# A change to a kernel

A Trainium2 kernel in raw Bass. Each change is traced through the code before it is run; then its result is given, and at the end why.

## The inputs

From the reference program:

~~~python
kernel_name = 'mk_xattn_ffn_d1_seqx_r4_5bc9c3'
~~~

The reference program's inputs, by name, type and shape:

~~~text
x: float32 [4, 512, 512]
ctx_2048: float32 [4, 512, 512]
L0_ffn_W1: float32 [2048, 512]
L0_ffn_W2: float32 [512, 2048]
L0_ffn_W3: float32 [2048, 512]
~~~

## The kernel

This version passes the check below. Parts that the changes do not touch are left out, as marked.

~~~python
from contextlib import ExitStack, contextmanager
import concourse.bass as bass
from concourse import mybir
F32 = mybir.dt.float32
F16 = mybir.dt.float16
I32 = mybir.dt.int32
ALU = mybir.AluOpType
ACT = mybir.ActivationFunctionType
AX_X = mybir.AxisListType.X
RMAX = bass.bass_isa.ReduceOp.max
P = 128
FP8_MAX = 448.0
ACT_EPS, W_EPS, LN_EPS = 1e-4, 1e-6, 1e-5
EXPONENT = 0x7F800000
ONE = 1 << 23
ROUNDER = 1.5 * 2.0 ** 20
LEAST_NORMAL = 2.0 ** -6
Z_SCALE = 2.0 ** 11
class Count:
    def __init__(self):
        self.base, self.n = 0, 0
    def next(self):
        self.n += 1
        return self.base + self.n
    @contextmanager
    def loop(self, index, trips, each):
        base, n = self.base, self.n
        self.base, self.n = base + index * each + n, 0
# ... lines 29 to 31 left out
def cols(t, start, n):
    return t[:, bass.ds(start, n)]
def blocks(ap):
    return ap.rearrange("p (k n) -> p k n", n=P)
def xattn_ffn(nc, x, ctx_w, w1, w2, w3, eye32_in, eye16_in, had_in, out):
    NB, S, D = x.shape
    H = w1.shape[0]
    KC = D // P
    TI = S // P
    HC = H // P
    assert D == 512 and S == 512 and KC == 4 and TI == 4 and HC == 16 and NB >= 3
    SLOTS = 4
    AHEAD = 5
    Q_FROM = 4
    NQ = 2 * TI
    W2_PER_CHUNK = 4
    G_FROM = 11
    PRODUCTS_AT = (4, 5, 7, 8)
    TURN_AT = 2
    UNIT_AT = (1, 2, 4, 5, 9, 10, 12, 13)
    x_rows = x.rearrange("b s d -> (b s) d")
    ctx_rows = ctx_w.rearrange("b s d -> (b s) d")
    out_rows = out.rearrange("b s d -> (b s) d")
    with ExitStack() as stack:
        def sb(name, shape, dt):
            return stack.enter_context(nc.sbuf_tensor(name, shape, dt))
        def sem(name):
            return stack.enter_context(nc.semaphore(name))
# ... lines 60 to 86 left out
        mv2 = sb("mv2", [P, TI, 2], F32)
        rs1 = sb("rs1", [P, TI], F32)
        rs2 = sb("rs2", [P, TI], F32)
# ... lines 90 to 111 left out
        ps_g = stack.enter_context(nc.psum_tensor("ps_g", [P, 2, 512], F32))
        ps_u = stack.enter_context(nc.psum_tensor("ps_u", [P, 2, 512], F32))
        ps_d = stack.enter_context(nc.psum_tensor("ps_d", [P, 2, 512], F32))
        ps_x = stack.enter_context(nc.psum_tensor("ps_x", [P, 2, 512], F32))
# ... lines 116 to 143 left out
        q_stored = sem("q_stored")
# ... lines 145 to 159 left out
        root_done = sem("root_done")
# ... lines 161 to 163 left out
        def alone(eng):
            eng.wait_ge(const_in, 48)
        def par(b):
            return b % 2
        def x_tile(b, i):
            return cols(x_sb, (par(b) * TI + i) * D, D)
        def d_bank(i):
            return ps_d[:].rearrange("p k n -> p (k n)")[:, bass.ds(i % 2 * 512, 512)]
        def gate_steps(eng, j0, j1, body, counter=None, each=0):
            trips = (j1 - j0) // 2
            if trips > 1:
                with eng.Fori(0, trips) as r, (counter or Count()).loop(r, trips, 2 * each):
                    for k in range(2):
                        body(j0 + k + r * 2, (j0 + k) % 2, k + r * 2)
            for j in range(j0 + 2 * trips if trips > 1 else j0, j1):
                body(j, j % 2, j - j0)
        def root_event(b, i):
            if isinstance(b, int) and b == 0:
                return 0 if i is None else 1
            return (b - 1) * (TI + 1) + 2 + (0 if i is None else i + 1)
        block = stack.enter_context(nc.Block())
        @block.sync
        def _(sp):
            def load_batch(b):
                for i in range(TI):
                    if not (isinstance(b, int) and b == 0):
                        sp.wait_ge(ctx_read, b * TI + i + 1 - TI)
                        alone(sp)
                        sp.wait_ge(ctx_in[i], b * 16)
# ... lines 193 to 203 left out
            def store_batch(b):
                for i in range(TI):
                    sp.wait_ge(out_ready, b * TI + (i + 1) + 2)
                    sp.dma_start(out_rows[bass.ds(b * S + i * P, P), :], x_tile(b, i)).then_inc(y_out[i], 16)
            def load_w2(dc, hq, wait):
                if wait:
                    sp.wait_ge(w2_turned, dc * 4 + hq - SLOTS + 1)
                    sp.wait_ge(sq_done, dc * 4 + hq - SLOTS + 1)
                sp.dma_start(ring[:, hq, :], w2[bass.ds(dc * P, P), hq * 512:(hq + 1) * 512]).then_inc(w_in[hq], 16)
            def load_w13(j, k, wait):
                for w, src in enumerate((w1, w3)):
                    slot = 2 * k + w
                    if wait:
                        sp.wait_ge(w13_turned, j * 2 + w - SLOTS + 1)
                    sp.dma_start(ring[:, slot, :], src[bass.ds(j * P, P), :]).then_inc(w_in[slot], 16)
            load_batch(0)
# ... lines 220 to 227 left out
            for j in range(2):
                for w in range(2):
                    sp.wait_ge(w2_turned, 4 * KC - SLOTS + 2 * j + w + 1)
                    sp.wait_ge(sq_done, 4 * KC - SLOTS + 2 * j + w + 1)
                load_w13(j, j, False)
            load_batch(1)
# ... lines 234 to 244 left out
        def _(pe):
            def turn_w2(t, hq):
                pe.wait_ge(w_in[hq], t // 4 * 16 + 16)
                if t > 0:
                    pe.wait_ge(w2_staged, t)
                for k in range(4):
                    last = nc.tensor.transpose(ps_d[:, 0, k * P:(k + 1) * P],
                                               ring[:, hq, k * P:(k + 1) * P], eye32[:])
                last.then_inc(w2_turned, 1)
            def mix_w2(t):
                pe.wait_ge(w2_staged, t + 1)
                if t > 0:
                    pe.wait_ge(w2_stored, t)
                nc.tensor.matmul(ps_d[:, 1, :], had[:], stage[:, t % 2, :],
                                 start=True, stop=True).then_inc(w2_mixed, 1)
            def turn_w13(j, k, first=False):
                for w in range(2):
                    pe.wait_ge(w_scaled, j * 2 + w + 1)
                    if first:
                        pe.wait_ge(w2_stored, HC)
                    else:
                        pe.wait_ge(w13_lo_done, j * 2 + (w - 1))
                    for c in range(KC):
                        last = nc.tensor.transpose(ps_d[:, w, c * P:(c + 1) * P],
                                                   ring[:, 2 * k + w, c * P:(c + 1) * P], eye32[:])
                    last.then_inc(w13_turned, 1)
            def turn_q(b, u, k, free):
                pe.wait_ge(q_done, b * NQ + u + 1)
                if free is not None:
                    pe.wait_ge(*free)
                for c in range(KC):
                    last = nc.tensor.transpose(ps_x[:, k, 0:D // 2].bitcast(F16)[:, c * P:(c + 1) * P],
                                               qb[:, k, c * P:(c + 1) * P], eye16[:])
                last.then_inc(q_turned, 1)
            def block_product(b, i, kb, bank):
                nc.tensor.matmul(bank, qt_x[:, kb, bass.ds(i * P, P)], qt_ctx[:, kb, :],
                                 start=True, stop=True).then_inc(g_ready, 1)
            def turn_z(b, i, free):
                pe.wait_ge(zlo_done, b * TI + i + 1)
                if free is not None:
                    pe.wait_ge(*free)
                for s in range(2):
                    for c in range(KC):
                        last = nc.tensor.transpose(ps_x[:, s, 0:D // 2].bitcast(F16)[:, c * P:(c + 1) * P],
                                                   z_hl[:, s, c * P:(c + 1) * P], eye16[:])
                last.then_inc(z_turned, 1)
            def project(bank, w, j, done):
                n = 0
                for c in range(KC):
                    for wt, zt in ((w13_hi, zt_hi), (w13_hi, zt_lo), (w13_lo, zt_hi)):
                        last = nc.tensor.matmul(bank, wt[:, w, c, bass.ds(j * P, P)], zt[:, c, :],
                                                start=n == 0, stop=n == 3 * KC - 1)
                        n += 1
                last.then_inc(done, 1)
            def gate_phase(b, weights, following):
                pe.wait_ge(zt_stored, b * TI + TI)
                alone(pe)
                def chunk(j, k, prep, unit, product):
                    pe.wait_ge(silu_done, b * HC + j + 1)
                    project(ps_g[:, k, :], 0, j, gate_ready)
                    if product is not None:
                        n, bank = product
                        pe.wait_ge(q_stored, (b + 1) * NQ + NQ - 1 + bank)
                        pe.wait_ge(g_used, (b + 1) * TI * KC + n - 1)
                        block_product(b + 1, 0, n, ps_x[:, bank, :])
                    pe.wait_ge(hid_done, b * HC + j + 1)
                    project(ps_u[:, k, :], 1, j, up_ready)
                    if unit is not None:
                        turn_q(b + 1, unit, k, (q_stored, (b + 1) * NQ + unit - 1))
                    if prep:
                        turn_w13(j + AHEAD, (k + AHEAD) % 2)
                f = following
                gate_steps(pe, 0, Q_FROM, lambda j, k, n: chunk(j, k, weights, None, None))
                gate_steps(pe, Q_FROM, G_FROM, lambda j, k, n: chunk(j, k, weights, n if f else None, None))
                if f:
                    chunk(G_FROM, G_FROM % 2, False, NQ - 1, (0, 0))
                    gate_steps(pe, G_FROM + 1, G_FROM + KC,
                               lambda j, k, n: chunk(j, k, False, None, (n + 1, (k + 1) % 2)))
                    chunk(HC - 1, (HC - 1) % 2, False, None, None)
                else:
                    gate_steps(pe, G_FROM, HC, lambda j, k, n: chunk(j, k, False, None, None))
            def down_phase(b, first, following):
                if first:
                    pe.wait_ge(w13_lo_done, 2 * HC)
                def tile(i, last_tile):
                    pe.wait_ge(out_ready, b * TI + i + 1)
                    n = 0
                    for c in range(HC):
                        pe.wait_ge(hlo_done, b * HC + (c + 1) + 2)
                        if first:
                            pe.wait_ge(w2_lo_done, c + 1)
                        for ht, s in ((h_hi, 0), (h_hi, 1), (h_lo, 0)):
                            last = nc.tensor.matmul(d_bank(i), ht[:, bass.ds(i * P + c * S, P)], w2r[:, c, s, :],
                                                    start=n == 0, stop=n == 3 * HC - 1)
                            n += 1
                        if following and c == TURN_AT:
                            turn_z(b + 1, i, None)
                        if following and not last_tile and c in PRODUCTS_AT:
                            kb = PRODUCTS_AT.index(c)
                            g = (b + 1) * TI * KC + i * KC + (KC + kb)
                            if kb < 2:
                                pe.wait_ge(zt_stored, (b + 1) * TI + i + 1)
                            else:
                                pe.wait_ge(g_used, g - 1)
                            block_product(b + 1, i + 1, kb, ps_x[:, kb % 2, :])
                    last.then_inc(down_ready, 1)
                with pe.Fori(0, TI - 1) as i:
                    tile(i, False)
                tile(TI - 1, True)
            pe.wait_ge(const_in, 48)
            for t in range(HC):
                turn_w2(t, t % 4)
                if t:
                    mix_w2(t - 1)
                if t in UNIT_AT:
                    u = UNIT_AT.index(t)
                    turn_q(0, u, u % 2, (q_stored, u - 1) if u >= 2 else None)
            mix_w2(HC - 1)
            pe.wait_ge(q_stored, NQ)
            def first_products(i):
                for kb in range(KC):
                    g = i * KC + kb
                    if g >= 4:
                        pe.wait_ge(g_used, g - 3)
                    block_product(0, i, kb, (ps_g if kb < 2 else ps_u)[:, kb % 2, :])
            first_products(0)
            for i in range(1, TI):
                first_products(i)
                turn_w13(i - 1, (i - 1) % 2, first=i == 1)
            for i in range(TI):
                turn_z(0, i, (zt_stored, i) if i else None)
            for j in range(TI - 1, AHEAD):
                turn_w13(j, j % 2)
            pe.wait_ge(g_used, TI * KC)
            gate_phase(0, True, True)
            down_phase(0, True, True)
            with pe.Fori(1, NB - 1) as b:
                gate_phase(b, False, True)
                down_phase(b, False, True)
            gate_phase(NB - 1, False, False)
            down_phase(NB - 1, False, False)
        @block.scalar
        def _(act):
            def store_q(b, u, k, dst, i):
                act.wait_ge(q_turned, b * NQ + u + 1)
                nc.scalar.copy(dst[:, :, bass.ds(i * P, P)],
                               blocks(ps_x[:, k, 0:D // 2].bitcast(F16))).then_inc(q_stored, 1)
            def split_w13(j):
                for w in range(2):
                    act.wait_ge(w13_turned, j * 2 + w + 1)
                    nc.scalar.copy(w13_hi[:, w, :, bass.ds(j * P, P)], blocks(ps_d[:, w, :])).then_inc(w13_hi_done, 1)
            def norm_w13(j, k):
                for w in range(2):
                    slot = 2 * k + w
                    act.wait_ge(w_in[slot], (KC + 1) * 16 + (j - k) * 8)
                    act.wait_ge(sq_done, j * 2 + (w + HC))
                    nc.scalar.activation(junk[:], ring[:, slot, :], ACT.Square,
                                         accum_out=cols(sq13, j * 2 + w, 1)).then_inc(sq_done, 1)
            def scale_w13(j, k):
                act.wait_ge(sc13_done, j + 1)
                for w in range(2):
                    tile = ring[:, 2 * k + w, :]
                    nc.scalar.mul(tile, tile, cols(sc13, j * 2 + w, 1)).then_inc(w_scaled, 1)
            def z_high(b, i, k):
                act.wait_ge(zn_done, b * TI + i + 1)
                if not (isinstance(b, int) and b == 0 and isinstance(i, int) and i == 0):
                    act.wait_ge(z_turned, b * TI + i)
                nc.scalar.mul(z_hl[:, 0, :], zb[:, k, :], Z_SCALE).then_inc(zhi_done, 1)
            def store_z(b, i):
                act.wait_ge(z_turned, b * TI + i + 1)
                for s, dst in enumerate((zt_hi, zt_lo)):
                    last = nc.scalar.copy(dst[:, :, bass.ds(i * P, P)], blocks(ps_x[:, s, 0:D // 2].bitcast(F16)))
                last.then_inc(zt_stored, 1)
            def gate_phase(b, weights, following):
                def chunk(j, k, prep, q):
                    s = (k + AHEAD + 1) % 2
                    act.wait_ge(gate_ready, b * HC + j + 1)
                    act.wait_ge(hlo_done, b * HC + j + 1)
                    nc.scalar.activation(hid[:, k, :], ps_g[:, k, :], ACT.Silu,
                                         scale=cols(silu_sc, j, 1)).then_inc(silu_done, 1)
                    if prep > 1:
                        norm_w13(j + (AHEAD + 1), s)
                    if following and isinstance(j, int) and j == HC - 1:
                        z_high(b + 1, 0, 0)
                    act.wait_ge(hid_done, b * HC + (j + 1) + 2)
                    nc.scalar.copy(cols(h_hi, j * S, S), hid[:, k, :]).then_inc(hhi_done, 1)
                    if q is not None:
                        u, dst, i = q
                        store_q(b + 1, u, k, dst, i)
                    if prep:
                        split_w13(j + AHEAD)
                    if prep > 1:
                        scale_w13(j + (AHEAD + 1), s)
                def w2_high(c, slot):
                    act.wait_ge(w2_scaled, c + 1)
                    nc.scalar.copy(w2r[:].rearrange("p c s n -> p (c s n)")[:, bass.ds(c * 2 * D, D)],
                                   ring[:, slot, :]).then_inc(w2_hi_done, 1)
                both, one = (2, 1) if weights else (0, 0)
                f = following
                def q_of(n):
                    return (n, qt_ctx, n) if f else None
                def q_of_x(n):
                    return (n + TI, qt_x, n) if f else None
                gate_steps(act, 0, Q_FROM, lambda j, k, n: chunk(j, k, both, None))
                gate_steps(act, Q_FROM, Q_FROM + TI, lambda j, k, n: chunk(j, k, both, q_of(n)))
                gate_steps(act, Q_FROM + TI, G_FROM - 1, lambda j, k, n: chunk(j, k, both, q_of_x(n)))
                chunk(G_FROM - 1, (G_FROM - 1) % 2, one, q_of_x(TI - 2))
                def product_chunk(j, k, n, q=None):
                    chunk(j, k, False, q)
                    if weights:
                        for c in range(W2_PER_CHUNK):
                            w2_high(n * W2_PER_CHUNK + c, c % SLOTS)
                product_chunk(G_FROM, G_FROM % 2, 0, q_of_x(TI - 1))
                gate_steps(act, G_FROM + 1, HC - 1, lambda j, k, n: product_chunk(j, k, n + 1))
                chunk(HC - 1, (HC - 1) % 2, False, None)
            def down_phase(b):
                with act.Fori(0, TI - 1) as i:
                    store_z(b + 1, i)
                    z_high(b + 1, i + 1, 0)
                store_z(b + 1, TI - 1)
            for t in range(HC):
                dc, hq = t // 4, t % 4
                act.wait_ge(w_in[hq], dc * 16 + 16)
                if t:
                    act.wait_ge(sq_done, t)
                nc.scalar.activation(junk[:], ring[:, hq, :], ACT.Square,
                                     accum_out=sq2[:, t:t + 1]).then_inc(sq_done, 1)
                act.wait_ge(w2_turned, t + 1)
                if t >= 2:
                    act.wait_ge(w2_mixed, t - 1)
                nc.scalar.copy(stage[:, t % 2, :], ps_d[:, 0, :]).then_inc(w2_staged, 1)
                if t:
                    s = t - 1
                    act.wait_ge(w2_mixed, s + 1)
                    nc.scalar.copy(w2_f32c[:, 4 * (s % 4):4 * (s % 4) + 4, (s // 4) * P:(s // 4 + 1) * P],
                                   blocks(ps_d[:, 1, :])).then_inc(w2_stored, 1)
                if t in UNIT_AT:
                    u = UNIT_AT.index(t)
                    store_q(0, u, u % 2, qt_ctx if u < TI else qt_x, u % TI)
            act.wait_ge(w2_mixed, HC)
            nc.scalar.copy(w2_f32c[:, HC - 4:HC, (KC - 1) * P:KC * P], blocks(ps_d[:, 1, :])).then_inc(w2_stored, 1)
            norm_w13(0, 0)
            def first_w13(j):
                scale_w13(j, j % 2)
                norm_w13(j + 1, (j + 1) % 2)
                split_w13(j)
            for j in range(TI - 1):
                first_w13(j)
            for i in range(TI):
                z_high(0, i, i % 2)
                store_z(0, i)
            for j in range(TI - 1, AHEAD):
                first_w13(j)
            scale_w13(AHEAD, AHEAD % 2)
            gate_phase(0, True, True)
            down_phase(0)
            with act.Fori(1, NB - 1) as b:
                gate_phase(b, False, True)
                down_phase(b)
            gate_phase(NB - 1, False, False)
        @block.gpsimd
        def _(pool):
            step = Count()
            def block_max(event, start, n):
                pool.wait_ge(camax_done, event + 1)
                alone(pool)
                nc.gpsimd.partition_all_reduce(cols(cmax, start, n), cols(camax, start, n), P, RMAX).then_inc(cmax_done, 1)
            def round_tile(b, u, k):
                pool.wait_ge(v_done, b * NQ + u + 1)
                nc.gpsimd.tensor_tensor(zb[:, k, :], zb[:, k, :], mb[:, k, :], ALU.add).then_inc(pool_step, 1)
                if not (isinstance(b, int) and b == 0 and u < 2):
                    pool.wait_ge(q_turned, b * NQ + u - 1)
                pool.wait_ge(pool_step, step.next())
                nc.gpsimd.tensor_tensor(qb[:, k, :], zb[:, k, :], mb[:, k, :], ALU.subtract).then_inc(q_done, 1)
            def butterfly(dc, n):
                stride, op = 1 << (n // 2), (ALU.add, ALU.subtract)[n % 2]
                a = w2_f32c[:, :, dc * P:(dc + 1) * P]
                src, dst = (a, fly[:]) if n // 2 % 2 == 0 else (fly[:], a)
                sv = src.rearrange("p (a t r) d -> p a t r d", t=2, r=stride)
                dv = dst.rearrange("p (a t r) d -> p a t r d", t=2, r=stride)
                if n == 0:
                    pool.wait_ge(w2_stored, 4 * dc + 4)
                    if dc:
                        pool.wait_ge(fly_done, dc)
                elif n % 2 == 0:
                    pool.wait_ge(pool_step, step.base + step.n)
                if stride == 1:
                    o, x0, x1 = dv[:, :, n % 2, 0, :], sv[:, :, 0, 0, :], sv[:, :, 1, 0, :]
                elif stride == 8:
                    o, x0, x1 = dv[:, 0, n % 2, :, :], sv[:, 0, 0, :, :], sv[:, 0, 1, :, :]
                else:
                    o, x0, x1 = dv[:, :, n % 2, :, :], sv[:, :, 0, :, :], sv[:, :, 1, :, :]
                last = nc.gpsimd.tensor_tensor(o, x0, x1, op)
                if n < 7:
                    last.then_inc(pool_step, 1)
                    step.next()
                else:
                    last.then_inc(fly_done, 1)
            def w2_scale(c):
                if c == 0:
                    pool.wait_ge(fly_done, KC)
                if c >= SLOTS:
                    pool.wait_ge(w2_lo_done, c - SLOTS + 1)
                nc.gpsimd.tensor_tensor(ring[:, c % SLOTS, :], cols(w2_f32, c * D, D),
                                        cols(rowmul, c, 1).broadcast_to([P, D]), ALU.mult).then_inc(w2_scaled, 1)
            def inverse_root(event, root):
                pool.wait_ge(var_done, event + 1)
                n = root.shape[1]
                nc.gpsimd.tensor_tensor(root, ve[:, 0:n], half[:, 0:n], ALU.pow).then_inc(root_done, 1)
            nc.gpsimd.memset(half[:], -0.5).then_inc(pool_step, 1)
            pool.wait_ge(pool_step, step.next())
            block_max(0, 0, KC)
            for i in range(1, TI):
                block_max(i, i * KC, KC)
                round_tile(0, i - 1, (i - 1) % 2)
            inverse_root(root_event(0, None), rs1[:])
            for u in range(TI - 1, NQ):
                round_tile(0, u, u % 2)
            for dc in range(2):
                for n in range(8):
                    butterfly(dc, n)
            inverse_root(root_event(0, 0), rs2[:])
            for n in range(8):
                butterfly(2, n)
            block_max(TI, 0, TI * KC)
            for n in range(8):
                butterfly(3, n)
            inverse_root(root_event(1, None), rs1[:])
            for u in range(NQ):
                round_tile(1, u, u % 2)
            pool.wait_ge(peaks_done, 1)
            nc.gpsimd.partition_all_reduce(gpeaks[:], peaks[:], P, RMAX).then_inc(gpeaks_done, 1)
            pool.wait_ge(rowmul_done, 1)
            pool.wait_ge(w13_turned, 2 * HC)
            for c in range(HC):
                w2_scale(c)
            for i in range(TI):
                inverse_root(root_event(1, i), rs2[:, 0:1])
            with pool.Fori(2, NB) as b:
                block_max(b + (TI - 1), 0, TI * KC)
                inverse_root(root_event(b, None), rs1[:])
                with step.loop(b - 2, NB - 2, NQ), pool.Fori(0, NQ // 2) as r, step.loop(r, NQ // 2, 2):
                    for k in range(2):
                        round_tile(b, r * 2 + k, k)
                for i in range(TI):
                    inverse_root(root_event(b, i), rs2[:, 0:1])
        @block.vector
        def _(dve):
            step = Count()
            def variance(var):
                nc.vector.tensor_scalar(ve[:, 0:var.shape[1]], var, LN_EPS, None, ALU.add).then_inc(var_done, 1)
            def row_stats(src, mv):
                alone(dve)
                nc.vector.bn_stats(bn[:], src).then_inc(dve_step, 1)
                dve.wait_ge(dve_step, step.next())
                alone(dve)
                nc.vector.bn_aggr(mv, bn[:]).then_inc(dve_step, 1)
                dve.wait_ge(dve_step, step.next())
                alone(dve)
            def x_stats(b, tiles):
                for i in tiles:
                    dve.wait_ge(x_in[i], b * 16 + 16)
                    row_stats(x_tile(b, i), mv1[:, i, :])
            def context_max(tiles):
                a, n = tiles.start, len(tiles)
                nc.vector.tensor_reduce(cols(camax, a * KC, n * KC),
                                        cols(ctx_sb, a * D, n * D).rearrange("p (k n) -> p k n", n=P), AX_X, ALU.max,
                                        apply_absolute_value=True).then_inc(camax_done, 1)
            def inverse_scales(peak, eps, safe, inverse, scales):
                nc.vector.tensor_scalar(safe, peak, eps, None, ALU.max).then_inc(dve_step, 1)
                dve.wait_ge(dve_step, step.next())
                nc.vector.reciprocal(inverse, safe).then_inc(dve_step, 1)
                nc.vector.tensor_scalar(scales, safe, 1.0 / FP8_MAX, None, ALU.mult).then_inc(dve_step, 1)
                step.next()
                dve.wait_ge(dve_step, step.next())
                nc.vector.tensor_scalar(inverse, inverse, FP8_MAX, None, ALU.mult).then_inc(dve_step, 1)
                dve.wait_ge(dve_step, step.next())
            def context_scales(event, start, n):
                dve.wait_ge(cmax_done, event + 1)
                c = cols(cmax, start, n)
                inverse_scales(c, W_EPS, cols(camax, start, n), c, cols(sw, start, n))
            def scale_and_rounders(src, inverse, k, done, reached):
                z = zb[:, k, :]
                nc.vector.tensor_tensor(blocks(z), blocks(src), inverse.unsqueeze(2).broadcast_to([P, KC, P]),
                                        ALU.mult).then_inc(done, 1)
                dve.wait_ge(done, reached())
                nc.vector.tensor_scalar(mb[:, k, :].bitcast(I32), z.bitcast(I32), EXPONENT, None,
                                        ALU.bitwise_and).then_inc(dve_step, 1)
                dve.wait_ge(dve_step, step.next())
                nc.vector.tensor_scalar(mb[:, k, :], mb[:, k, :], LEAST_NORMAL, ROUNDER, ALU.max,
                                        ALU.mult).then_inc(v_done, 1)
            def buffers_free(b, u):
                dve.wait_ge(q_done, b * NQ + u - 1)
            def quantise_context(b, i, k):
                scale_and_rounders(cols(ctx_sb, i * D, D), cols(cmax, i * KC, KC), k, ctx_read, lambda: b * TI + i + 1)
            def normalise_tokens(b, i, k):
                nc.vector.tensor_scalar(zb[:, k, :], x_tile(b, i), mv1[:, i, 0:1], rs1[:, i:i + 1], ALU.subtract,
                                        ALU.mult).then_inc(dve_step, 1)
                dve.wait_ge(dve_step, step.next())
                nc.vector.tensor_reduce(xamax[:], blocks(zb[:, k, :]), AX_X, ALU.max,
                                        apply_absolute_value=True).then_inc(dve_step, 1)
                step.next()
            def quantise_tokens(i, k):
                dve.wait_ge(dve_step, step.base + step.n)
                inverse_scales(xamax[:], ACT_EPS, safe[:], rq[:], cols(sx, i * KC, KC))
                scale_and_rounders(zb[:, k, :], rq[:], k, dve_step, step.next)
            def block_scales():
                shape = [P, TI, KC, TI]
                a = sx[:].rearrange("p (i k) -> p i k", i=TI).unsqueeze(3).broadcast_to(shape)
                w = sw[:].rearrange("p (n k) -> p k n", n=TI).unsqueeze(1).broadcast_to(shape)
                nc.vector.tensor_tensor(coef[:].rearrange("p (i k n) -> p i k n", i=TI, k=KC), a, w,
                                        ALU.mult).then_inc(dve_step, 1)
                dve.wait_ge(dve_step, step.next())
                alone(dve)
            def add_product(b, i, kb, bank):
                g = (b * TI + i) * KC + kb
                dve.wait_ge(g_ready, g + 1)
                if not isinstance(g, int) or g > 0:
                    dve.wait_ge(g_used, g)
                for nb in range(TI):
                    y = cols(x_sb, (par(b) * TI + i) * D + nb * P, P)
                    last = nc.vector.scalar_tensor_tensor(
                        out=y, in0=bank[:, nb * P:(nb + 1) * P], scalar=cols(coef, (i * KC + kb) * TI + nb, 1),
                        in1=y, op0=ALU.mult, op1=ALU.add)
                last.then_inc(g_used, 1)
            def y_stats(b, i, mv):
                dve.wait_ge(g_used, (b * TI + i) * KC + KC)
                row_stats(x_tile(b, i), mv)
            def normalise(b, i, k, mv, root, free):
                if free is not None:
                    dve.wait_ge(zlo_done, free)
                nc.vector.tensor_scalar(zb[:, k, :], x_tile(b, i), mv, root, ALU.subtract,
                                        ALU.mult).then_inc(zn_done, 1)
            def z_low(b, i, k):
                dve.wait_ge(zhi_done, b * TI + i + 1)
                dve.wait_ge(zn_done, b * TI + i + 1)
                nc.vector.scalar_tensor_tensor(out=z_hl[:, 1, :], in0=zb[:, k, :], scalar=Z_SCALE, in1=z_hl[:, 0, :],
                                               op0=ALU.mult, op1=ALU.subtract).then_inc(zlo_done, 1)
            def bits(dst, src, n, m, done):
                nc.vector.tensor_scalar(dst.bitcast(I32), src.bitcast(I32), float(n), float(m), ALU.mult,
                                        ALU.add).then_inc(done, 1)
            def scales_w13(j):
                dve.wait_ge(sq_done, j * 2 + (2 + HC))
                t = cols(tb13, j * 2, 2)
                nc.vector.tensor_scalar(t.bitcast(I32), cols(sq13, j * 2, 2).bitcast(I32), 24, 23,
                                        ALU.logical_shift_right, ALU.logical_shift_left).then_inc(dve_step, 1)
                dve.wait_ge(dve_step, step.next())
                bits(cols(silu_sc, j, 1), cols(tb13, j * 2, 1), 1, 39 * ONE, dve_step)
                bits(cols(hid_sc, j, 1), cols(tb13, j * 2, 1), -1, 169 * ONE, dve_step)
                step.next()
                step.next()
                bits(cols(sc13, j * 2, 2), t, -1, 204 * ONE, sc13_done)
            def low_w13(j):
                for w in range(2):
                    dve.wait_ge(w13_hi_done, j * 2 + w + 1)
                    at = (slice(None), w, slice(None), bass.ds(j * P, P))
                    nc.vector.tensor_tensor(w13_lo[at], blocks(ps_d[:, w, :]), w13_hi[at],
                                            ALU.subtract).then_inc(w13_lo_done, 1)
# ... lines 703 to 707 left out
            def hidden_low(b, j, k):
                dve.wait_ge(hhi_done, b * HC + j + 1)
                nc.vector.tensor_tensor(cols(h_lo, j * S, S), hid[:, k, :], cols(h_hi, j * S, S),
                                        ALU.subtract).then_inc(hlo_done, 1)
            def w2_low(c, slot):
                dve.wait_ge(w2_hi_done, c + 1)
                flat = w2r[:].rearrange("p c s n -> p (c s n)")
                nc.vector.tensor_tensor(flat[:, bass.ds(c * 2 * D + D, D)], ring[:, slot, :],
                                        flat[:, bass.ds(c * 2 * D, D)], ALU.subtract).then_inc(w2_lo_done, 1)
            def weight_scales():
                dve.wait_ge(w_scaled, 2 * HC)
                bits(sc13[:], tb13[:], 1, 50 * ONE, dve_step)
                dve.wait_ge(dve_step, step.next())
                pair = sc13[:].rearrange("p (j w) -> p w j", w=2)
                nc.vector.tensor_tensor(rowmul[:], pair[:, 0, :], pair[:, 1, :], ALU.mult).then_inc(dve_step, 1)
                dve.wait_ge(dve_step, step.next())
                dve.wait_ge(sq_done, HC)
                nc.vector.tensor_reduce(peaks[:, 0:1], sq2[:], AX_X, ALU.max).then_inc(dve_step, 1)
                dve.wait_ge(dve_step, step.next())
                nc.vector.tensor_reduce(peaks[:, 1:2], rowmul[:], AX_X, ALU.max).then_inc(peaks_done, 1)
                dve.wait_ge(gpeaks_done, 1)
                nc.vector.tensor_scalar(gs[:, 0:1].bitcast(I32), gpeaks[:, 0:1].bitcast(I32), 24, 23,
                                        ALU.logical_shift_right, ALU.logical_shift_left).then_inc(dve_step, 1)
                dve.wait_ge(dve_step, step.next())
                bits(gs[:, 1:2], gs[:, 0:1], -1, 198 * ONE, dve_step)
                bits(gs[:, 2:3], gs[:, 0:1], 1, 50 * ONE, dve_step)
                bits(gs[:, 3:4], gpeaks[:, 1:2], -1, 254 * ONE, dve_step)
                step.next()
                step.next()
                dve.wait_ge(dve_step, step.next())
                nc.vector.tensor_scalar(rowmul[:], rowmul[:], gs[:, 3:4], gs[:, 1:2], ALU.mult,
                                        ALU.mult).then_inc(rowmul_done, 1)
                nc.vector.tensor_scalar(outmul[:], gpeaks[:, 1:2], 2.0 ** 30 / float(H) ** 0.5, gs[:, 2:3], ALU.mult,
                                        ALU.mult).then_inc(dve_step, 1)
                dve.wait_ge(dve_step, step.next())
            def gate_phase(b, weights, following):
                def chunk(j, k, prep, ahead, between, after):
                    ahead()
                    if prep:
                        low_w13(j + (AHEAD - 1))
                    hidden(b, j, k)
                    if prep > 1:
                        scales_w13(j + (AHEAD + 1))
                    between()
                    hidden_low(b, j, k)
                    after()
                def nothing():
                    pass
                both, one = (2, 1) if weights else (0, 0)
                p = 3 * weights
                q0 = Q_FROM - 1
                if not following:
                    gate_steps(dve, 0, HC, lambda j, k, n: chunk(j, k, 0, nothing, nothing, nothing))
                    return
                for i in range(TI):
                    dve.wait_ge(ctx_in[i], b * 16 + 32)
                context_max(range(TI))
                chunk(0, 0, both, nothing, nothing, nothing)
                context_scales(b + TI, 0, TI * KC)
                chunk(1, 1, both, nothing, nothing, lambda: x_stats(b + 1, (0, 1)))
                chunk(2, 0, both, nothing, nothing, lambda: x_stats(b + 1, (2, 3)))
                variance(mv1[:, :, 1])
                def context_unit(j, k, n):
                    def unit():
                        buffers_free(b + 1, n)
                        quantise_context(b + 1, n, (k + 1) % 2)
                    chunk(j, k, both, unit, nothing, nothing)
                gate_steps(dve, q0, q0 + TI, context_unit, step, p + 1)
                dve.wait_ge(root_done, root_event(b + 1, None) + 1)
                alone(dve)
                def token_start(i):
                    buffers_free(b + 1, TI + i)
                    normalise_tokens(b + 1, i, i % 2)
                token_start(0)
                for i in range(TI):
                    chunk(q0 + TI + i, (q0 + i) % 2, both if i < TI - 1 else one, lambda: quantise_tokens(i, i % 2),
                          (lambda: token_start(i + 1)) if i < TI - 1 else nothing, nothing)
                block_scales()
                if weights:
                    low_w13(HC - 1)
                    weight_scales()
                def product_chunk(j, k, n):
                    def convert():
                        for c in range(W2_PER_CHUNK):
                            w2_low(n * W2_PER_CHUNK + c, c % SLOTS)
                    chunk(j, k, 0, lambda: add_product(b + 1, 0, n, ps_x[:, (k + 1) % 2, :]), nothing,
                          convert if weights else nothing)
                gate_steps(dve, G_FROM, G_FROM + KC, product_chunk)
                y_stats(b + 1, 0, mv2[:, 0, :])
                variance(mv2[:, 0, 1:2])
                dve.wait_ge(root_done, root_event(b + 1, 0) + 1)
                normalise(b + 1, 0, 0, mv2[:, 0, 0:1], rs2[:, 0:1], (b + 1) * TI)
                chunk(HC - 1, (HC - 1) % 2, 0, nothing, lambda: z_low(b + 1, 0, 0), nothing)
            def down_phase(b, following):
                def z_of(i):
                    dve.wait_ge(root_done, root_event(b + 1, i) + 1)
                    normalise(b + 1, i, 0, mv2[:, 0, 0:1], rs2[:, 0:1], (b + 1) * TI + i)
                    z_low(b + 1, i, 0)
                def store(i):
                    dve.wait_ge(down_ready, b * TI + i + 1)
                    y = x_tile(b, i)
                    nc.vector.scalar_tensor_tensor(out=y, in0=d_bank(i), scalar=outmul[:, 0:1], in1=y,
                                                   op0=ALU.mult, op1=ALU.add).then_inc(out_ready, 1)
                with dve.Fori(0, TI - 1) as i, step.loop(i, TI - 1, 2 * following):
                    if following:
                        for kb in range(KC):
                            add_product(b + 1, i + 1, kb, ps_x[:, kb % 2, :])
                        y_stats(b + 1, i + 1, mv2[:, 0, :])
                        variance(mv2[:, 0, 1:2])
                        z_of(i + 1)
                    store(i)
                store(TI - 1)
# ... lines 820 to 823 left out
            for i in range(TI):
# ... lines 825 to 831 left out
                if i == TI - 2:
                    x_stats(0, range(TI))
                    variance(mv1[:, :, 1])
            dve.wait_ge(root_done, root_event(0, None) + 1)
            for i in range(TI):
                buffers_free(0, TI + i)
                normalise_tokens(0, i, i % 2)
                quantise_tokens(i, i % 2)
            block_scales()
            for i in range(TI):
                for kb in range(KC):
                    add_product(0, i, kb, (ps_g if kb < 2 else ps_u)[:, kb % 2, :])
                scales_w13(i)
                if i:
                    low_w13(i - 1)
                y_stats(0, i, mv2[:, i, :])
            variance(mv2[:, :, 1])
            dve.wait_ge(root_done, root_event(0, 0) + 1)
            for i in range(TI):
                normalise(0, i, i % 2, mv2[:, i, 0:1], rs2[:, i:i + 1], i - 1 if i > 1 else None)
                z_low(0, i, i % 2)
            for j in range(TI - 1, AHEAD):
                scales_w13(j + 1)
                if j < AHEAD - 1:
                    low_w13(j)
            gate_phase(0, True, True)
            down_phase(0, True)
            with dve.Fori(1, NB - 1) as b:
                with step.loop(b - 1, NB - 2, 4 + TI * 2 + TI * 1 + TI * 8 + 1 + TI * 2):
                    gate_phase(b, False, True)
                    down_phase(b, True)
            gate_phase(NB - 1, False, False)
            down_phase(NB - 1, False)
_INS = ["x", "ctx_2048", "L0_ffn_W1", "L0_ffn_W2", "L0_ffn_W3"]
def kernel(**inputs):
# ... lines 867 to 879 left out
    for name, a in [(n, _np.ascontiguousarray(inputs[n])) for n in _INS] + list(consts.items()):
        arrays[f"in_{name}_dram"] = a
        aps[name] = nc.dram_tensor(f"in_{name}_dram", a.shape, _mybir.dt.from_np(a.dtype), kind="ExternalInput").ap()
    shape = inputs["x"].shape
    out = nc.dram_tensor("out_0_dram", shape, _mybir.dt.float32, kind="ExternalOutput").ap()
# ... lines 885 to 889 left out
~~~

## The check

Each version is built for the chip and then run in the instruction-level simulator with its race detector on. The run must end, and the outputs must be finite and agree with the reference within bounds. A version can fail by a data race, a semaphore race, a deadlock, NaN or inf, wrong values, a read of memory that it has not written, or a refusal by the build. The simulator fills memory that was never written with NaN and refuses most reads of bytes that still belong to an earlier tile.

## Change 1, to the kernel above

~~~diff
--- before.py
+++ after.py
@@ -41,10 +41,11 @@
     HC = H // P
     assert D == 512 and S == 512 and KC == 4 and TI == 4 and HC == 16 and NB >= 3
     SLOTS = 4
-    AHEAD = 5
+    AHEAD = 4
     Q_FROM = 4
     NQ = 2 * TI
-    W2_PER_CHUNK = 4
+    FLY_ROOTS, FLY_MAX, FLY_X, FLY_UNITS = (3, 3, 3, 2), 3, 6, (1, 1, 1, 1, 2, 2, 2, 2)
+    W2_SPLIT = (3, 4, 3, 6)
     G_FROM = 11
     PRODUCTS_AT = (4, 5, 7, 8)
     TURN_AT = 2
@@ -178,9 +179,7 @@
             for j in range(j0 + 2 * trips if trips > 1 else j0, j1):
                 body(j, j % 2, j - j0)
         def root_event(b, i):
-            if isinstance(b, int) and b == 0:
-                return 0 if i is None else 1
-            return (b - 1) * (TI + 1) + 2 + (0 if i is None else i + 1)
+            return b * (TI + 1) + (0 if i is None else i + 1)
         block = stack.enter_context(nc.Block())
         @block.sync
         def _(sp):
@@ -317,7 +316,7 @@
                 gate_steps(pe, 0, Q_FROM, lambda j, k, n: chunk(j, k, weights, None, None))
                 gate_steps(pe, Q_FROM, G_FROM, lambda j, k, n: chunk(j, k, weights, n if f else None, None))
                 if f:
-                    chunk(G_FROM, G_FROM % 2, False, NQ - 1, (0, 0))
+                    chunk(G_FROM, G_FROM % 2, weights, NQ - 1, (0, 0))
                     gate_steps(pe, G_FROM + 1, G_FROM + KC,
                                lambda j, k, n: chunk(j, k, False, None, (n + 1, (k + 1) % 2)))
                     chunk(HC - 1, (HC - 1) % 2, False, None, None)
@@ -352,29 +351,32 @@
                     tile(i, False)
                 tile(TI - 1, True)
             pe.wait_ge(const_in, 48)
-            for t in range(HC):
+            def step_w2(t):
                 turn_w2(t, t % 4)
                 if t:
                     mix_w2(t - 1)
-                if t in UNIT_AT:
-                    u = UNIT_AT.index(t)
-                    turn_q(0, u, u % 2, (q_stored, u - 1) if u >= 2 else None)
-            mix_w2(HC - 1)
-            pe.wait_ge(q_stored, NQ)
             def first_products(i):
                 for kb in range(KC):
                     g = i * KC + kb
                     if g >= 4:
                         pe.wait_ge(g_used, g - 3)
                     block_product(0, i, kb, (ps_g if kb < 2 else ps_u)[:, kb % 2, :])
+            for t in range(HC - 2):
+                step_w2(t)
+                if t in UNIT_AT:
+                    u = UNIT_AT.index(t)
+                    turn_q(0, u, u % 2, (q_stored, u - 1) if u >= 2 else None)
+            pe.wait_ge(q_stored, NQ)
             first_products(0)
-            for i in range(1, TI):
-                first_products(i)
-                turn_w13(i - 1, (i - 1) % 2, first=i == 1)
+            step_w2(HC - 2)
+            first_products(1)
+            step_w2(HC - 1)
+            mix_w2(HC - 1)
             for i in range(TI):
                 turn_z(0, i, (zt_stored, i) if i else None)
-            for j in range(TI - 1, AHEAD):
-                turn_w13(j, j % 2)
+                if i + 2 < TI:
+                    first_products(i + 2)
+                turn_w13(i, i % 2, first=i == 0)
             pe.wait_ge(g_used, TI * KC)
             gate_phase(0, True, True)
             down_phase(0, True, True)
@@ -416,7 +418,7 @@
                     last = nc.scalar.copy(dst[:, :, bass.ds(i * P, P)], blocks(ps_x[:, s, 0:D // 2].bitcast(F16)))
                 last.then_inc(zt_stored, 1)
             def gate_phase(b, weights, following):
-                def chunk(j, k, prep, q):
+                def chunk(j, k, prep, q, z0=False):
                     s = (k + AHEAD + 1) % 2
                     act.wait_ge(gate_ready, b * HC + j + 1)
                     act.wait_ge(hlo_done, b * HC + j + 1)
@@ -424,7 +426,7 @@
                                          scale=cols(silu_sc, j, 1)).then_inc(silu_done, 1)
                     if prep > 1:
                         norm_w13(j + (AHEAD + 1), s)
-                    if following and isinstance(j, int) and j == HC - 1:
+                    if z0:
                         z_high(b + 1, 0, 0)
                     act.wait_ge(hid_done, b * HC + (j + 1) + 2)
                     nc.scalar.copy(cols(h_hi, j * S, S), hid[:, k, :]).then_inc(hhi_done, 1)
@@ -448,15 +450,18 @@
                 gate_steps(act, 0, Q_FROM, lambda j, k, n: chunk(j, k, both, None))
                 gate_steps(act, Q_FROM, Q_FROM + TI, lambda j, k, n: chunk(j, k, both, q_of(n)))
                 gate_steps(act, Q_FROM + TI, G_FROM - 1, lambda j, k, n: chunk(j, k, both, q_of_x(n)))
-                chunk(G_FROM - 1, (G_FROM - 1) % 2, one, q_of_x(TI - 2))
-                def product_chunk(j, k, n, q=None):
-                    chunk(j, k, False, q)
-                    if weights:
-                        for c in range(W2_PER_CHUNK):
-                            w2_high(n * W2_PER_CHUNK + c, c % SLOTS)
-                product_chunk(G_FROM, G_FROM % 2, 0, q_of_x(TI - 1))
-                gate_steps(act, G_FROM + 1, HC - 1, lambda j, k, n: product_chunk(j, k, n + 1))
-                chunk(HC - 1, (HC - 1) % 2, False, None)
+                chunk(G_FROM - 1, (G_FROM - 1) % 2, both, q_of_x(TI - 2))
+                chunk(G_FROM, G_FROM % 2, one, q_of_x(TI - 1))
+                if weights:
+                    done = 0
+                    for j, count in enumerate(W2_SPLIT, G_FROM + 1):
+                        chunk(j, j % 2, False, None, z0=j == HC - 1)
+                        for c in range(done, done + count):
+                            w2_high(c, c % SLOTS)
+                        done += count
+                else:
+                    gate_steps(act, G_FROM + 1, HC - 1, lambda j, k, n: chunk(j, k, False, None))
+                    chunk(HC - 1, (HC - 1) % 2, False, None, z0=following)
             def down_phase(b):
                 with act.Fori(0, TI - 1) as i:
                     store_z(b + 1, i)
@@ -484,18 +489,15 @@
             act.wait_ge(w2_mixed, HC)
             nc.scalar.copy(w2_f32c[:, HC - 4:HC, (KC - 1) * P:KC * P], blocks(ps_d[:, 1, :])).then_inc(w2_stored, 1)
             norm_w13(0, 0)
-            def first_w13(j):
-                scale_w13(j, j % 2)
-                norm_w13(j + 1, (j + 1) % 2)
-                split_w13(j)
-            for j in range(TI - 1):
-                first_w13(j)
+            scale_w13(0, 0)
+            norm_w13(1, 1)
             for i in range(TI):
                 z_high(0, i, i % 2)
                 store_z(0, i)
-            for j in range(TI - 1, AHEAD):
-                first_w13(j)
-            scale_w13(AHEAD, AHEAD % 2)
+                split_w13(i)
+                scale_w13(i + 1, (i + 1) % 2)
+                if i + 2 <= AHEAD:
+                    norm_w13(i + 2, i % 2)
             gate_phase(0, True, True)
             down_phase(0)
             with act.Fori(1, NB - 1) as b:
@@ -560,25 +562,31 @@
             inverse_root(root_event(0, None), rs1[:])
             for u in range(TI - 1, NQ):
                 round_tile(0, u, u % 2)
-            for dc in range(2):
-                for n in range(8):
-                    butterfly(dc, n)
-            inverse_root(root_event(0, 0), rs2[:])
-            for n in range(8):
-                butterfly(2, n)
+            flown = iter(range(8 * KC))
+            def butterflies(count):
+                for _ in range(count):
+                    m = next(flown)
+                    butterfly(m // 8, m % 8)
+            for i, count in enumerate(FLY_ROOTS):
+                butterflies(count)
+                inverse_root(root_event(0, i), rs2[:, i:i + 1])
+            butterflies(FLY_MAX)
             block_max(TI, 0, TI * KC)
-            for n in range(8):
-                butterfly(3, n)
+            butterflies(FLY_X)
             inverse_root(root_event(1, None), rs1[:])
             for u in range(NQ):
                 round_tile(1, u, u % 2)
+                butterflies(FLY_UNITS[u])
+            assert next(flown, None) is None
             pool.wait_ge(peaks_done, 1)
             nc.gpsimd.partition_all_reduce(gpeaks[:], peaks[:], P, RMAX).then_inc(gpeaks_done, 1)
             pool.wait_ge(rowmul_done, 1)
             pool.wait_ge(w13_turned, 2 * HC)
             for c in range(HC):
                 w2_scale(c)
-            for i in range(TI):
+                if c == HC - W2_SPLIT[-1]:
+                    inverse_root(root_event(1, 0), rs2[:, 0:1])
+            for i in range(1, TI):
                 inverse_root(root_event(1, i), rs2[:, 0:1])
             with pool.Fori(2, NB) as b:
                 block_max(b + (TI - 1), 0, TI * KC)
@@ -780,24 +788,31 @@
                     normalise_tokens(b + 1, i, i % 2)
                 token_start(0)
                 for i in range(TI):
-                    chunk(q0 + TI + i, (q0 + i) % 2, both if i < TI - 1 else one, lambda: quantise_tokens(i, i % 2),
+                    chunk(q0 + TI + i, (q0 + i) % 2, both, lambda: quantise_tokens(i, i % 2),
                           (lambda: token_start(i + 1)) if i < TI - 1 else nothing, nothing)
                 block_scales()
+                def product_chunk(j, k, n, prep=0):
+                    chunk(j, k, prep, lambda: add_product(b + 1, 0, n, ps_x[:, (k + 1) % 2, :]), nothing, nothing)
+                def split_w2(c0, c1):
+                    for c in range(c0, c1):
+                        w2_low(c, c % SLOTS)
+                done = 0
                 if weights:
-                    low_w13(HC - 1)
+                    product_chunk(G_FROM, G_FROM % 2, 0, one)
                     weight_scales()
-                def product_chunk(j, k, n):
-                    def convert():
-                        for c in range(W2_PER_CHUNK):
-                            w2_low(n * W2_PER_CHUNK + c, c % SLOTS)
-                    chunk(j, k, 0, lambda: add_product(b + 1, 0, n, ps_x[:, (k + 1) % 2, :]), nothing,
-                          convert if weights else nothing)
-                gate_steps(dve, G_FROM, G_FROM + KC, product_chunk)
+                    for n in range(1, KC):
+                        product_chunk(G_FROM + n, (G_FROM + n) % 2, n, one if n == 1 else 0)
+                        split_w2(done, done + W2_SPLIT[n - 1])
+                        done += W2_SPLIT[n - 1]
+                else:
+                    gate_steps(dve, G_FROM, G_FROM + KC, product_chunk)
                 y_stats(b + 1, 0, mv2[:, 0, :])
                 variance(mv2[:, 0, 1:2])
                 dve.wait_ge(root_done, root_event(b + 1, 0) + 1)
                 normalise(b + 1, 0, 0, mv2[:, 0, 0:1], rs2[:, 0:1], (b + 1) * TI)
                 chunk(HC - 1, (HC - 1) % 2, 0, nothing, lambda: z_low(b + 1, 0, 0), nothing)
+                if weights:
+                    split_w2(done, HC)
             def down_phase(b, following):
                 def z_of(i):
                     dve.wait_ge(root_done, root_event(b + 1, i) + 1)
@@ -838,22 +853,25 @@
                 normalise_tokens(0, i, i % 2)
                 quantise_tokens(i, i % 2)
             block_scales()
+            def first_z(i):
+                dve.wait_ge(root_done, root_event(0, i) + 1)
+                normalise(0, i, i % 2, mv2[:, i, 0:1], rs2[:, i:i + 1], i - 1 if i > 1 else None)
             for i in range(TI):
                 for kb in range(KC):
                     add_product(0, i, kb, (ps_g if kb < 2 else ps_u)[:, kb % 2, :])
+                    if i and kb == 1:
+                        first_z(i - 1)
+                if i:
+                    z_low(0, i - 1, (i - 1) % 2)
+                y_stats(0, i, mv2[:, i, :])
+                variance(mv2[:, i, 1:2])
                 scales_w13(i)
-                if i:
-                    low_w13(i - 1)
-                y_stats(0, i, mv2[:, i, :])
-            variance(mv2[:, :, 1])
-            dve.wait_ge(root_done, root_event(0, 0) + 1)
-            for i in range(TI):
-                normalise(0, i, i % 2, mv2[:, i, 0:1], rs2[:, i:i + 1], i - 1 if i > 1 else None)
-                z_low(0, i, i % 2)
-            for j in range(TI - 1, AHEAD):
-                scales_w13(j + 1)
-                if j < AHEAD - 1:
-                    low_w13(j)
+                if i > 1:
+                    low_w13(i - 2)
+            first_z(TI - 1)
+            z_low(0, TI - 1, (TI - 1) % 2)
+            low_w13(AHEAD - 2)
+            scales_w13(AHEAD)
             gate_phase(0, True, True)
             down_phase(0, True)
             with dve.Fori(1, NB - 1) as b:
~~~

### Trace

1. The diff, in order.
- Constants: `AHEAD` 5→4; `FLY_ROOTS`, `FLY_MAX`, `FLY_X`, `FLY_UNITS`, `W2_SPLIT` replace `W2_PER_CHUNK`.
- `root_event`: five events for every batch, batch 0 included (`root_done`, `var_done`).
- PE gate: chunk 11 also turns w13 (`ps_d`, `w13_turned`).
- PE prologue: products mixed with the last w2 steps; `turn_z` mixed with products and `turn_w13`.
- ACT gate: `z0` flag, one more `both`/`one` chunk, w2 split 3,4,3,6.
- ACT prologue: z and w13 work interleaved.
- Pool: butterflies spread out; `rs2` column roots; the event (1,0) root inside the w2 loop.
- DVE gate: `weight_scales` after chunk 11, w2 halves by `W2_SPLIT`, six of them after chunk 15.
- DVE prologue: z of tile i-1 inside tile i; one variance per tile.

2. Is every w13 block handled once?
- PE: prologue turns 0..3; chunks 0..11 turn j+4 = 4..15.
- ACT: norm 0, 1, then 2, 3, 4; gate chunks 0..10 norm 5..15. Scales 0, then 1..4, then 5..15. Splits 0..3, then 4..15 in chunks 0..11.
- DVE: scales 0..3, 4, then 5..15. Lows 0 (i=2), 1 (i=3), `low_w13(AHEAD - 2)` = 2, then j+3 for chunks 0..12 = 3..15.
- Parity: `s = (k + AHEAD + 1) % 2` is the parity of j+5. Slots agree.

3. Can the new prologue deadlock?
- PE's units all fall at t ≤ 13, so `q_stored` reaches 8 before `first_products(0)`.
- `first_products(1)` waits `g_used` 1..4, which DVE's tile 0 gives before `scales_w13(0)` blocks on `sq_done` 18.
- PE then finishes step 15 and the last mix. ACT stores, norms 0, scales 0 (`sc13_done` 1) and norms 1.
- DVE tile 1: `g_ready` 6, then `first_z(0)` on `root_done` 2. Pool gives that after three butterflies, which need `w2_stored` 4.
- `z_low(0)` needs `zhi_done` 1, which ACT gives after norm 1. `scales_w13(1)` needs 20, already there.

4. Middle trip, i=1 on PE and ACT.
- `turn_z(0,1)` needs `zlo_done` 2 and `zt_stored` 1.
- `first_products(3)` waits `g_used` 9..12, given by DVE tile 2.
- `turn_w13(1)` waits `w13_lo_done` 1, 2 from `low_w13(0)`, issued in DVE tile 2 after `w13_hi_done` 1, 2. ACT split 0 comes before `z_high(1)`, so that is met.
- Norm 3 needs its slot loaded: threshold 80+(3-1)*8 = 96, six loads of 16. The loader waits `w13_turned` 3, 4, already given.

5. Last trip, i=3. `first_z(3)` waits `root_done` 5 and `zlo_done` 2; `z_low` needs `zhi_done` 4. ACT reaches that after split 2, scale 3 (`sc13_done` 4) and norm 4 (`w13_turned` 5, 6). `turn_w13(3)` needs low 5, 6 from `low_w13(2)`. ACT's `scale_w13(4)` needs `sc13_done` 5, and `scales_w13(4)` needs `sq_done` 26, reached by norm 4. No cycle.

6. Are buffers reused too early? `ve` is rewritten for tile i only after `first_z(i-1)` waited `root_done` i+1. `zb[:,k]` is rewritten after `zlo_done` i-1, and that `z_low` waited for `zhi_done`. `ps_x` is rewritten after `(zt_stored, i)`. The first z write to `ps_x` follows `pe.wait_ge(q_stored, NQ)`. Pool's last reads of `zb` are covered through `q_stored` 8.

7. PSUM `ps_d`: the first w13 turn waits `w2_stored` 16. `low_w13(15)` reads `ps_d` in DVE chunk 12, and the down phase waits `w13_lo_done` 32. Does PE read `w13_lo` block 15 early? Before chunk 15, chunk 14 waited `hid_done` 15. ACT's wait for chunk j on `(j + 1) + 2` shows an offset of two, so that covers hidden(12), queued behind `low_w13(15)`. VectorE is a strict FIFO in the Trainium skill's PSUM page, and a wait on `w13_hi_done` also preceded that write. Safe.

8. Root events: batch 0 uses 0..4, batch 1 uses 5..9, the loop starts at 10. `variance` calls: 1 + 4 in the prologue, the sixth in gate 0, then four more; event e waits e+1. The counts match, also `root_event(2, None)` = 10 with `var_done` 11.

9. Butterflies: 11+3+6+12 = 32, matching `assert next(flown, None) is None`. Does mixing break `pool_step`? Each n<7 increments and calls `step.next()`; `round_tile` does the same for its add, and waits on the full count. Even n>0 waits `step.base + step.n`, all earlier increments. Only one engine increments it. The total before the batch loop is unchanged. The GPSIMD page warns that consecutive Pool instructions do not join the cores; butterflies move along the free dimension only, so each core reads its own partitions.

10. Gate 0 around w2. `weight_scales` waits `w_scaled` 32 (ACT chunk 10) and `gpeaks_done`, which needs Pool past unit 7, all butterflies and `peaks_done` 1, which DVE gives in `weight_scales` before it waits `gpeaks_done`; none of these waits on DVE work behind that wait. Pool's `w13_turned` 32 comes from PE chunk 11, needing `w13_lo_done` 30 from DVE chunk 11. ACT split 15 and DVE low 15 follow in chunks 11 and 12.

11. Splits: ACT and DVE both do 0..2, 3..6, 7..9, then 10..15. DVE waits `root_done` 7 with `w2_lo_done` at 10. Pool issues that root after `w2_scale(10)`, which needs `w2_lo_done` 7. `w2_scale(14)` needs 11, given in the last split; by then `z_low` has run. The ring is overwritten only after all turns, and `w2_scale(c)` waits for the low half of c-4. No cycle.

12. DVE `step`: the looped context units have `p + 1` = 4, equal to one bitwise step plus three in `scales_w13`. Chunk 10's extra three are counted in Python. The loop over later batches takes the unchanged branch, with the same total.

13. Memory: no new tensor. Butterflies now run until about chunk 10, so `fly` lives longer. Its declaration is left out (lines 60 to 111), as is part of the loader; no printed line shows it sharing bytes with `h_hi` or `h_lo`. Early `store_z` overlaps reads of `qt_x` and `qt_ctx`; the gate phase already has PE reading `zt_hi` while `store_q` writes those, so they are distinct buffers.

14. Operands: `mv2[:, i, 1:2]`, `rs2[:, i:i+1]` are [P,1] float32 columns in SBUF, legal for VectorE and GpSimd. `z0` fires once at chunk 15.

15. Weighing: no printed line yields a fault. The riskiest new access is DVE's `first_z(i - 1)` reading `rs2` and writing `zb` between products, closed by `dve.wait_ge(root_done, root_event(0, i) + 1)` and the `zlo_done` wait. The remaining doubt is the longer life of `fly`. The forecast is that it passes.

Verdict before the run: it passes the check (chance of passing: 80 in 100).

### Result

The version passed the check.

## Why change 1 passed

A near version deadlocked:

~~~text
DeadlockException: Deadlock detected!
simulate(): machine quiescent with 27 timeline(s) still parked — deadlock:
  core 0 I-1483: parked on SemWait { wait: SyncWait { sync_type: semaphore, id: 123, ant_name: Some("zlo_done"), wait_mode: sem_ge_reg, wait_value: None, wait_reg: Some("PE_tmp_1480") }, receive_overhead_ns: 29 }
  core 0 I-204: parked on SemWait { wait: SyncWait { sync_type: semaphore, id: 124, ant_name: Some("out_ready"), wait_mode: sem_ge_imm, wait_value: Some(3), wait_reg: None }, receive_overhead_ns: 0 }
[cut]
~~~

From that version to this one:

~~~diff
--- before.py
+++ after.py
@@ -585,5 +585,7 @@
             for c in range(HC):
                 w2_scale(c)
-            for i in range(TI):
+                if c == HC - W2_SPLIT[-1]:
+                    inverse_root(root_event(1, 0), rs2[:, 0:1])
+            for i in range(1, TI):
                 inverse_root(root_event(1, i), rs2[:, 0:1])
             with pool.Fori(2, NB) as b:
~~~

The easiest place to break is the cycle between Pool and DVE in the first gate phase. Each `w2_scale(c)` with c at least 4 waits `pool.wait_ge(w2_lo_done, c - SLOTS + 1)`. Before its z of tile 0, DVE has done only 3 + 4 + 3 = 10 low halves; the last six come in `split_w2(done, HC)`, after chunk 15. Yet before it calls `normalise`, DVE waits for `root_done` 7, the event (1, 0).

Here Pool issues that root at `if c == HC - W2_SPLIT[-1]`, so after `w2_scale(10)`, which needs `w2_lo_done` 7. DVE moves on, and the last split later gives the 11 and 12 that `w2_scale(14)` and `w2_scale(15)` need.

The near version issued the root after all 16 scales. Pool then stops at `w2_scale(14)` on 11, while DVE holds at 10 and waits for `root_done` 7. The printed parks are likely downstream of that pair: PE on `zlo_done` in `turn_z` of the down phase, and the `out_ready` wait for 3, which fits `store_batch` of batch 0, tile 0. The cut message does not print the Pool and DVE waits. The rule comes from the code: a wait's increment must not stand behind that same wait.

The trace in hindsight. The forecast was right. Step 11 decided it: it set `root_done` 7 against `w2_lo_done` 10, put the root after `w2_scale(10)` with its need of 7, and put the 11 for `w2_scale(14)` in the last split. Step 15 named `first_z(i - 1)` as the riskiest access, though the near version broke at the pair in step 11.

Step 7 rested on an offset of two inferred for `hid_done`, whose writer `hidden` is left out. Step 13 rested on the left-out declaration of `fly` and part of the loader. The pass settles both for the simulator only; a chip run is not run.

To carry over. When a root or other result is queued behind a ring of slot-limited steps on one engine, count how many slots the waiting engine frees before it needs that result, and check that the queue can reach it with that count.
